# A change to a kernel

A Trainium2 kernel in raw Bass. Each change is traced through the code before it is run; then its result is given, and at the end why.

## The inputs

From the reference program:

~~~python
kernel_name = 'mk_perceiver_d1_seqx_r2_b5b8dc'
~~~

The reference program's inputs, by name, type and shape:

~~~text
x: float32 [2, 128, 2048]
ctx_4096: float32 [2, 2048, 2048]
L0_xattn_x1_scale: float32 [1]
L0_xattn_x1_zp: float32 [1]
L0_xattn_x2_scale: float32 [1]
L0_xattn_x2_zp: float32 [1]
L0_attn_Wq: float32 [2048, 2048]
L0_attn_Wkv: float32 [2048, 128]
L0_attn_Wo: float32 [2048, 2048]
L0_ffn_qweight: int32 [256, 2048]
L0_ffn_qzeros: int32 [16, 256]
L0_ffn_scales: float32 [16, 2048]
L0_ffn_bias: float32 [2048]
~~~

## The kernel

This version passes the check below. Parts that the changes do not touch are left out, as marked.

~~~python
import numpy as np
import concourse.bass as bass
from concourse import mybir
from contextlib import ExitStack
F32 = mybir.dt.float32
F32R = mybir.dt.float32r
BF16 = mybir.dt.bfloat16
U8 = mybir.dt.uint8
U16 = mybir.dt.uint16
I32 = mybir.dt.int32
ALU = mybir.AluOpType
ACT = mybir.ActivationFunctionType
AXX = mybir.AxisListType.X
P = 128
B = 2
D = 2048
KT = D // P
CH = 512
NCH = D // CH
HEADS = 32
DH = D // HEADS
GRP = 4
PAIRS = KT // GRP
UNITS = B * GRP
EPS = 1e-5
QSHIFT = 128.0
MASKED = -3.0e38
# ... lines 28 to 31 left out
GROUPSIZE = 128
QROWS = D * BITS // 32
HALVES = QROWS // P
PACK = 32 // BITS
# ... lines 36 to 39 left out
CBLK = 32
W_Q, W_O, W_F, W_END = 0, 16, 32, 48
USED = list(range(W_O + 3)) + [W_O + 4, W_O + 3] + list(range(W_O + 5, W_END))
# ... lines 43 to 48 left out
def slopes():
    start = 2.0 ** (-2.0 ** (-(np.log2(HEADS) - 3)))
    return [float(np.float32(start ** (i + 1))) for i in range(HEADS)]
def perceiver(nc, x, ctx_in, s1, z1, s2, z2, wq, wkv, wo, qweight, qzeros, scales, bias, out):
# ... lines 53 to 56 left out
    with ExitStack() as ec:
        def sb(name, shape, dt):
            return ec.enter_context(nc.sbuf_tensor(name, shape, dt))
        def sem(name):
            return ec.enter_context(nc.semaphore(name))
        resid = sb("resid", [P, B, D], F32)
        work = sb("work", [P, B, D], F32)
# ... lines 64 to 69 left out
        xt = sb("xt", [P, 2, KT, B * P], F32R)
        xt_hi, xt_lo = xt[:, 0], xt[:, 1]
# ... lines 72 to 77 left out
        scale = sb("scale", [P, HALVES, D], F32)
# ... lines 79 to 82 left out
            pass
        hd = sb("hd", [P, 2, KT, B * P], F32R)
        hd_hi, hd_lo = hd[:, 0], hd[:, 1]
        with nc.sbuf_tensor("q8", [P, Q8, D], U8) as q8:
# ... lines 87 to 103 stand in the diff
        group_sum = sb("group_sum", [P, B, P], F32)
        rsum = sb("rsum", [P, B * P], F32R)
        prm_row = sb("prm_row", [1, 4], F32)
        one_cols = sb("one_cols", [1, P], F32)
# ... lines 108 to 116 left out
        stats = sb("stats", [P, B, NCH, 6], F32)
# ... lines 118 to 126 left out
        row_no = sb("row_no", [P, 1], I32)
        lower_row = sb("lower_row", [P, 1], F32)
        sel_at = sb("sel_at", [P, 2, NCH], F32)
# ... lines 130 to 136 stand in the diff
        corr_up = work[:, 0].bitcast(F32R)
# ... lines 138 to 144 stand in the diff
        lo_slots = [w_lo[:, s] for s in range(RING)] + [xt_lo.rearrange("p k m -> p (k m)")[:, 0:D]]
        raw_slots = [raw[:, s] for s in range(RING)] + [raw_fifth[:]]
        ctx_slots = [raw[:, s] for s in range(RING)] + [ctx_more[:, s] for s in range(RING)]
        ctx_pair_slots = [t[:, s:s + 2] for t in (raw, ctx_more) for s in (0, 2)]
        bank = ec.enter_context(nc.psum_tensor("bank", [P, 8, CH], F32))
# ... lines 150 to 155 left out
        w_loaded = [sem(f"w_loaded{s}") for s in range(RING + 1)]
        packed_loaded = [sem(f"packed_loaded{h}") for h in range(HALVES)]
        scales_loaded = [sem(f"scales_loaded{h}") for h in range(HALVES)]
# ... lines 159 to 164 stand in the diff
        pool_step = sem("pool_step")
        kq_set = sem("kq_set")
        dve_step = sem("dve_step")
# ... lines 168 to 178 left out
        sel_rows = sem("sel_rows")
# ... lines 180 to 184 left out
        tr_done = sem("tr_done")
        hi_out = sem("hi_out")
        lo_out = sem("lo_out")
# ... lines 188 to 194 left out
        w_used = sem("w_used")
        q_done = sem("q_done")
        kv_done = sem("kv_done")
# ... lines 198 to 214 stand in the diff
        corr_set = sem("corr_set")
        corr_hi = sem("corr_hi")
        corr_split = sem("corr_split")
# ... lines 218 to 225 left out
        rs_out = sem("rs_out")
        o_done = sem("o_done")
        resid2 = sem("resid2")
# ... lines 229 to 240 stand in the diff
            return (1, 2, 3, 5)[g] if n == 1 else 4 * (n % B) + g
        def nibble_values(m, e):
            return nib_slots[m].bitcast(BF16).rearrange("p (n e) -> p n e", e=2)[:, :, e]
# ... lines 244 to 249 left out
        def slot_free(engine, w):
            if w >= RING:
                engine.wait_ge(w_used, USED.index(before_in_slot(w)) + 1)
        def attention_over(engine):
            engine.wait_ge(lo_out, 4 * B + UNITS)
        @block.sync
        def _(sp):
# ... lines 257 to 268 left out
            def load_granule(rows, base, w):
                slot_free(sp, w)
                n, kq = divmod(w - base, 4)
                sp.dma_start(raw_slots[slot_of(w)].rearrange("p (t n) -> p t n", t=4),
                             rows[:, 4 * kq:4 * kq + 4, n * CH:(n + 1) * CH]).then_inc(w_loaded[slot_of(w)], 16)
            for w in range(W_Q, W_O):
# ... lines 275 to 279 left out
                load_granule(wq_rows, W_Q, w)
                if w in (9, 13):
                    h = (w - 9) // 4
                    for i in range(GROUPS // HALVES):
                        g = h * (GROUPS // HALVES) + i
                        sp.dma_start(scale[i * PER_GROUP:(i + 1) * PER_GROUP, h, :],
                                     scales[g:g + 1, :].to_broadcast([PER_GROUP, D])).then_inc(scales_loaded[h], 16)
            for w in range(W_O, W_O + 12):
                load_granule(wo_rows, W_O, USED[w])
                if w == W_O + RING:
                    sp.wait_ge(corr_zero, 1)
                    for blk in range(3):
                        r = slice(CBLK * blk, CBLK * blk + GROUPS)
# ... lines 293 to 306 left out
            for b in range(B):
                for n in range(NCH):
                    c = slice(n * CH, (n + 1) * CH)
                    sp.wait_ge(final_set, NCH * b + n + 1)
                    sp.dma_start(out[b, :, c], resid[:, b, c]).then_inc(stored, 16)
            sp.wait_ge(stored, 16 * B * NCH)
        @block.gpsimd
        def _(pool):
            steps = [0]
            def link(ins):
                steps[0] += 1
                ins.then_inc(pool_step, 1)
                pool.wait_ge(pool_step, steps[0])
            nc.gpsimd.memset(one_cols[:], 1.0).then_inc(idents_set, 1)
            nc.gpsimd.memset(eps_col[:], EPS / 4).then_inc(eps_set, 1)
            link(nc.gpsimd.memset(ident16[:], 0.0))
            nc.gpsimd.affine_select(out=ident16[:], in_=ident16[:], compare_op=ALU.not_equal, fill=1.0, base=0,
                                    pattern=[[-1, P]], channel_multiplier=1).then_inc(idents_set, 1)
            nc.gpsimd.memset(ones16[:], 1.0).then_inc(idents_set, 1)
            link(nc.gpsimd.memset(ident[:], 0.0))
            nc.gpsimd.affine_select(out=ident[:], in_=ident[:], compare_op=ALU.not_equal, fill=1.0, base=0,
                                    pattern=[[-1, P]], channel_multiplier=1).then_inc(idents_set, 1)
            nc.gpsimd.iota(row_no[:], pattern=[[0, 1]], base=0, channel_multiplier=1).then_inc(sel_rows, 1)
            link(nc.gpsimd.memset(sel_at[:], 0.0))
            for part in range(2):
                for half in range(2):
                    link(nc.gpsimd.affine_select(out=sel_at[:, part], in_=sel_at[:, part], compare_op=ALU.not_equal,
# ... lines 334 to 343 stand in the diff
            link(nc.gpsimd.memset(part_lo[:], 0.0))
            link(nc.gpsimd.memset(part_lo[CBLK:2 * CBLK, 0:1], -1.0))
            nc.gpsimd.memset(part_lo[2 * CBLK:3 * CBLK, 1:2], -1.0).then_inc(masks_set, 1)
            pool.wait_ge(masks_set, 1)
            for w in range(2):
# ... lines 349 to 355 stand in the diff
        @block.scalar
        def _(act):
            def sqrt_of(n):
                b = n % B
                act.wait_ge(var_set, n + 1)
                nc.scalar.activation(sd2[:, b:b + 1], mv[:, b, 1:2], ACT.Sqrt, bias=eps_col[:],
                                     scale=0.25).then_inc(sd_set, 1)
            def round_ctx(i):
# ... lines 364 to 369 left out
                nc.scalar.activation(q8[:, i % Q8], ctx_slots[i % CTX_RING], ACT.Identity, bias=prm[:, 3:4],
                                     scale=inv[:, 2:3]).then_inc(ctx_q, 1)
            def quantise_rows(b):
                act.wait_ge(norm1, b + 1)
                nc.scalar.activation(a8[:, b], work[:, b, :], ACT.Identity, bias=prm[:, 1:2],
                                     scale=inv[:, 0:1]).then_inc(a8_set, 1)
            def upper(n, g):
                b = n % B
                to = xt_hi if n < B else hd_hi
                act.wait_ge(tr_done, 4 * n + g + 1)
                nc.scalar.activation(to[:, 4 * g:4 * g + 4, b * P:(b + 1) * P],
                                     bank[:, tr_bank(n, g), :].rearrange("p (t m) -> p t m", t=4),
                                     ACT.Copy).then_inc(hi_out, 1)
            def upper_w(i):
                w = USED[i]
                s = slot_of(w)
                act.wait_ge(w_loaded[s], arrivals(w))
# ... lines 387 to 408 stand in the diff
            def exps(u):
                act.wait_ge(mx_set, u + 1)
                prob = prob_slots[u % 3]
                for h in range(2 * PAIRS):
                    c = slice(h * P, (h + 1) * P)
# ... lines 414 to 429 stand in the diff
            act.wait_ge(eps_set, 1)
            nc.scalar.activation(warm[:], eps_col[:], ACT.Sqrt)
            sqrt_of(0)
# ... lines 433 to 457 left out
                upper(1, g)
            act.wait_ge(wkv_loaded, 16)
            act.wait_ge(at_done, B)
# ... lines 461 to 495 stand in the diff
                values = nib_slots[m]
                nc.scalar.activation(values.bitcast(BF16), values.bitcast(U16), ACT.Copy,
                                     bias=-8.0).then_inc(d8_set, 1)
# ... lines 499 to 502 left out
            nc.scalar.activation(corr_up, corr, ACT.Copy).then_inc(corr_hi, 1)
            for w in range(W_O + 13, W_O + 16):
                upper_w(w)
            def group_sums(b, groups):
                for g in groups:
                    rows = work[:, b, g * GROUPSIZE:(g + 1) * GROUPSIZE]
                    ins = nc.scalar.activation(rows, rows, ACT.Copy, accum_out=group_sum[:, b, g:g + 1])
                if g == GROUPS - 1:
                    ins.then_inc(rs_sum, 1)
                    act.wait_ge(rs_sum, b + 1)
                    nc.scalar.activation(sum_copies(b), sums_twice(b), ACT.Copy).then_inc(rs_rows, 1)
# ... lines 514 to 529 left out
        def _(dve):
            steps = [0]
            def link(ins):
                steps[0] += 1
                ins.then_inc(dve_step, 1)
                dve.wait_ge(dve_step, steps[0])
            def moments(b, ins):
                link(ins)
                nc.vector.bn_aggr(mv[:, b, :], stats[:, b].rearrange("p c s -> p (c s)")).then_inc(var_set, 1)
            def stats_of(b, n):
                return nc.vector.bn_stats(stats[:, b, n, :], resid[:, b, n * CH:(n + 1) * CH])
            def reciprocal_sd(n):
                b = n % B
                dve.wait_ge(var_set, n + 1)
                nc.vector.tensor_scalar(var4[:, b:b + 1], mv[:, b, 1:2], 0.25, EPS / 4, ALU.mult, ALU.add)
                dve.wait_ge(sd_set, n + 1)
                link(nc.vector.reciprocal(nt[:, 0:1], sd2[:, b:b + 1]))
                link(nc.vector.scalar_tensor_tensor(out=nt[:, 1:2], in0=nt[:, 0:1], scalar=var4[:, b:b + 1],
                                                    in1=sd2[:, b:b + 1], op0=ALU.mult, op1=ALU.add))
                link(nc.vector.reciprocal(rstd[:, b:b + 1], nt[:, 1:2]))
            def normalise(b):
                return nc.vector.tensor_scalar(work[:, b, :], resid[:, b, :], mv[:, b, 0:1], rstd[:, b:b + 1],
                                               ALU.subtract, ALU.mult)
            def remainder(n, g):
                b = n % B
                hi, lo = (xt_hi, xt_lo) if n < B else (hd_hi, hd_lo)
                dve.wait_ge(hi_out, 4 * n + g + 1 + (0 if n < B else UNITS))
                nc.vector.tensor_tensor(lo[:, 4 * g:4 * g + 4, b * P:(b + 1) * P],
                                        bank[:, tr_bank(n, g), :].rearrange("p (t m) -> p t m", t=4),
                                        hi[:, 4 * g:4 * g + 4, b * P:(b + 1) * P].bitcast(F32),
                                        ALU.subtract).then_inc(lo_out, 1)
            def remainder_w(i):
                s = slot_of(USED[i])
# ... lines 563 to 566 left out
            link(nc.vector.tensor_copy(prm[:], bank[:, 5, 0:4]))
            link(nc.vector.reciprocal(inv[:], prm[:]))
            link(nc.vector.tensor_scalar(dif[:], prm[:], -1.0, QSHIFT, ALU.mult, ALU.add))
            link(nc.vector.tensor_tensor(ss[:], prm[:, 0:1], prm[:, 2:3], ALU.mult))
            nc.vector.tensor_scalar(kdd[:], dif[:, 1:2], dif[:, 3:4], float(D), ALU.mult, ALU.mult).then_inc(prm_set, 1)
            def selector():
                dve.wait_ge(sel_rows, 2)
                link(nc.vector.tensor_scalar(row_no[:], row_no[:], 16, None, ALU.bitwise_and))
                nc.vector.tensor_scalar(lower_row[:], row_no[:], -1.0 / 16, None, ALU.mult)
                link(nc.vector.tensor_copy(dif_hi[:], dif[:, 1:2]))
                link(nc.vector.tensor_tensor(dif_lo[:], dif[:, 1:2], dif_hi[:].bitcast(F32), ALU.subtract))
                link(nc.vector.tensor_scalar(sel_col[:], sel_at[:, 1], dif_lo[:], None, ALU.mult))
                link(nc.vector.scalar_tensor_tensor(out=sel_col[:], in0=sel_at[:, 0], scalar=dif_hi[:].bitcast(F32),
                                                    in1=sel_col[:], op0=ALU.mult, op1=ALU.add))
                for n in range(NCH):
                    ins = nc.vector.tensor_scalar(sel[:, n, :], ones16[:], sel_col[:, n:n + 1], None, ALU.mult)
                ins.then_inc(sel_set, 1)
            def first_moments(b):
                dve.wait_ge(x_loaded[b], 16)
                for n in range(NCH):
# ... lines 587 to 591 left out
            def shift_first(b):
                dve.wait_ge(a8_set, b + 1)
                nc.vector.tensor_scalar(a16[:, b, :], a8[:, b, :], -QSHIFT, None, ALU.add, ALU.add,
                                        accum_out=rowsum[:, b:b + 1]).then_inc(a16_set, 1)
                dve.wait_ge(a16_set, b + 1)
            def add_row_term(b):
                link(nc.vector.tensor_scalar(rowterm[:, b:b + 1], rowsum[:, b:b + 1], dif[:, 3:4], kdd[:],
                                             ALU.mult, ALU.add))
                link(nc.vector.tensor_scalar(rowterm[:, b:b + 1], rowterm[:, b:b + 1], ss[:], None, ALU.mult))
                link(nc.vector.tensor_scalar(resid[:, b, :], resid[:, b, :], rowterm[:, b:b + 1], None, ALU.add))
# ... lines 602 to 607 left out
            def convert_ctx(i):
# ... lines 609 to 611 left out
                nc.vector.tensor_scalar(q16[:, i % 2], q8[:, i % Q8], -QSHIFT, None, ALU.add).then_inc(ctx_c, 1)
            def colsums(b):
                dve.wait_ge(ctx_mm, KT * (b + 1))
                link(nc.vector.tensor_copy(colsum_hi[:], bank[:, COLSUM_BANK[b], :]))
                nc.vector.scalar_tensor_tensor(out=colsum[:], in0=colsum_hi[:].bitcast(F32), scalar=lower_row[:],
                                               in1=bank[:, COLSUM_BANK[b], :], op0=ALU.mult,
                                               op1=ALU.add).then_inc(colsum_out, 1)
            def first_residual(b, n):
                c = slice(n * CH, (n + 1) * CH)
                dve.wait_ge(ctx_done, NCH * b + CTX_ORDER[b].index(n) + 1)
                nc.vector.scalar_tensor_tensor(out=resid[:, b, c], in0=bank[:, 4 * b + n, :], scalar=ss[:],
                                               in1=resid[:, b, c], op0=ALU.mult, op1=ALU.add).then_inc(resid1, 1)
            def first_stats(b, n):
                dve.wait_ge(resid1, NCH * b + CTX_ORDER[b].index(n) + 1)
# ... lines 626 to 677 left out
            for w in range(2, 4):
                remainder_w(w)
            dve.wait_ge(kv_hi_set, 1)
# ... lines 681 to 710 stand in the diff
                dve.wait_ge(score_out, u + 1)
                nc.vector.tensor_reduce(neg_mx[:, u % 2, :], prob_slots[u % 3].rearrange("p (h k) -> p h k", k=P), AXX,
                                        ALU.min).then_inc(mx_set, 1)
            def over_sum(u):
                dve.wait_ge(exp_done, u + 1)
                link(nc.vector.reciprocal(rden[:, u % 2, :], den[:, u % 2, :]))
# ... lines 717 to 738 stand in the diff
                remainder_w(4 * n + 3)
# ... lines 740 to 755 stand in the diff
                    dve.wait_ge(o_done, n + 1)
                else:
                    dve.wait_ge(w_used, USED.index(W_O + 4 * n + 3) + 1)
                nc.vector.tensor_tensor(resid[:, b, c], bank[:, O_BANK[n][b], :], resid[:, b, c],
                                        ALU.add).then_inc(resid2, 1)
                dve.wait_ge(resid2, B * n + b + 1)
                return stats_of(b, n)
            def nibbles(m):
                h, s = divmod(m, 4)
                dve.wait_ge(packed_loaded[h], 16)
                if m in (2, 4):
                    dve.wait_ge(tr_done, 4 * (m // 2 + 2))
                    dve.wait_ge(rs_sum, m // 2)
                elif m >= 3:
                    dve.wait_ge(f_lo_set, 2 * (m - 3) + 2)
                nc.vector.tensor_scalar(nib_slots[m].bitcast(I32), packed[:, h, :], BITS * s, 0x000F000F,
                                        ALU.logical_shift_right, ALU.bitwise_and).then_inc(nib_set, 1)
            def ffn_upper(j):
                m, e = divmod(j, 2)
                dve.wait_ge(d8_set, m + 1)
                slot_free(dve, W_F + j)
                nc.vector.tensor_tensor(hi_slots[slot_of(W_F + j)], nibble_values(m, e), scale_hi[:, m // 4, :],
                                        ALU.mult).then_inc(f_hi_set, 1)
            def ffn_lower(j):
                m, e = divmod(j, 2)
                nc.vector.tensor_tensor(lo_slots[slot_of(W_F + j)], nibble_values(m, e), scale[:, m // 4, :],
                                        ALU.mult).then_inc(f_lo_set, 1)
# ... lines 783 to 787 left out
            rows = slice(0, 3 * CBLK)
            zi = corr_z[rows, :].bitcast(I32)
            for j in range(PACK):
                ins = nc.vector.tensor_scalar(zi.rearrange("p (n j) -> p n j", j=PACK)[:, :, j], zraw[rows, :],
                                              BITS * j, 15, ALU.logical_shift_right, ALU.bitwise_and)
            link(ins)
            remainder_w(W_O + 8)
            link(nc.vector.tensor_scalar(corr_z[rows, :], zi, -1.0, 7.0, ALU.mult, ALU.add))
            remainder_w(W_O + 9)
            nc.vector.tensor_tensor(corr[rows, :], corr[rows, :], corr_z[rows, :], ALU.mult).then_inc(corr_set, 1)
# ... lines 798 to 803 left out
            nc.vector.scalar_tensor_tensor(out=corr_r[:], in0=corr_up.bitcast(F32), scalar=part_lo[:, 0:1],
                                           in1=corr, op0=ALU.mult, op1=ALU.add).then_inc(corr_split, 1)
# ... lines 806 to 830 left out
            for j in range(3, KT):
                ffn_upper(j)
                if j == 3:
                    dve.wait_ge(rs_done, 1)
                    nc.vector.tensor_copy(rsum_t.bitcast(F32R), bank[:, 7, 0:B * P]).then_inc(rs_set, 1)
                    dve.wait_ge(rs_set, 1)
                    nc.vector.scalar_tensor_tensor(out=rsum[:], in0=rsum_t, scalar=part_lo[:, 1:2],
                                                   in1=bank[:, 7, 0:B * P], op0=ALU.mult,
                                                   op1=ALU.add).then_inc(rs_out, 1)
# ... lines 840 to 842 left out
            for b in range(B):
                for n in range(NCH):
                    c = slice(n * CH, (n + 1) * CH)
                    dve.wait_ge(ffn_done, NCH * b + n + 1)
                    nc.vector.tensor_tensor(resid[:, b, c], bank[:, 4 * b + n, :], resid[:, b, c],
                                            ALU.add).then_inc(final_set, 1)
        @block.tensor
        def _(pe):
            mm = nc.tensor.matmul
# ... lines 852 to 858 left out
            def ctx_tile(b, k):
# ... lines 860 to 862 left out
                for n in range(NCH):
                    mm(bank[:, 4 * b + n, :], at[:, k, b * P:(b + 1) * P], q16[:, i % 2, n * CH:(n + 1) * CH],
# ... lines 865 to 867 left out
                for n in range(NCH):
                    r = P // NCH * n
                    ins = mm(bank[r:r + P // NCH, COLSUM_BANK[b], :], ones16[:, 0:P // NCH],
                             q16[:, i % 2, n * CH:(n + 1) * CH], start=start, stop=stop)
                ins.then_inc(ctx_mm, 1)
            def zero_point(b):
                pe.wait_ge(colsum_out, b + 1)
                for n in CTX_ORDER[b]:
                    mm(bank[:, 4 * b + n, :], sel[:, n, :], colsum[:], start=False,
                       stop=True).then_inc(ctx_done, 1)
            def transposes(n, tiles=range(KT)):
                b = n % B
                pe.wait_ge(norm_set, n + 1)
                for t in tiles:
                    g = t // 4
                    if n < B:
                        rows = work[:, b, :].rearrange("m (p t) -> m t p", t=KT)[:, t, :]
                    else:
                        h, r = divmod(t, PACK)
                        j = r // 2 + 4 * (r % 2)
                        rows = work[:, b, :].rearrange("m (h p j) -> m h j p", h=HALVES, j=PACK)[:, h, j, :]
                    if n == 0 and t == 12:
                        pe.wait_ge(lo_out, 1)
                    if n == 1 and t == 0:
                        pe.wait_ge(colsum_out, B)
                    ins = nc.tensor.transpose(bank[:, tr_bank(n, g), (t % 4) * P:(t % 4 + 1) * P], rows, ident[:])
                    if t % 4 == 3:
                        ins.then_inc(tr_done, 1)
            def three_products(out_bank, x_hi, x_lo, w, c, first, last):
                hi, lo = hi_slots[slot_of(w)], lo_slots[slot_of(w)]
                mm(bank[:, out_bank, :], x_hi, hi[:, c], start=first, stop=False)
                mm(bank[:, out_bank, :], x_hi, lo[:, c], start=False, stop=False)
                return mm(bank[:, out_bank, :], x_lo, hi[:, c], start=False, stop=last)
            def q_by_upper(w, b):
                pe.wait_ge(w_hi_set, w + 1)
                pe.wait_ge(lo_out, 4 * (b + 1))
                if b == 1:
                    pe.wait_ge(resid1, B * NCH)
# ... lines 906 to 912 stand in the diff
                    pe.wait_ge(w_lo_pool, w + 1)
                else:
# ... lines 915 to 921 stand in the diff
                elif k == KT - 1:
                    ins.then_inc(q_done, 1)
# ... lines 924 to 934 stand in the diff
                elif kq == 3:
                    ins.then_inc(q_done, 1)
            def keys_values():
                pe.wait_ge(kv_lo_set, 1)
                pe.wait_ge(lo_out, 8)
                pe.wait_ge(resid1, B * NCH)
# ... lines 941 to 1002 stand in the diff
                w = W_O + i
                pe.wait_ge(w_lo_set, USED.index(w) - 1)
# ... lines 1005 to 1014 stand in the diff
                for t in range(4):
                    k, m = 4 * kq + t, slice(b * P, (b + 1) * P)
                    ins = three_products(O_BANK[n][b], hd_hi[:, k, m], hd_lo[:, k, m], w, slice(t * CH, (t + 1) * CH),
                                         k == 0, k == KT - 1)
                if b == B - 1:
                    ins.then_inc(w_used, 1)
                elif kq == 3:
                    ins.then_inc(o_done, 1)
            def sums_transposed():
                pe.wait_ge(rs_rows, B)
                pe.wait_ge(lo_out, 4 * B + UNITS + 8)
                for b in range(B):
                    ins = nc.tensor.transpose(bank[:, 7, b * P:(b + 1) * P], group_sum[:, b, :], ident[:])
                ins.then_inc(rs_done, 1)
            def f_part(j, b, n, part):
                left, right = ((hd_hi, hi_slots), (hd_lo, hi_slots), (hd_hi, lo_slots))[part]
                return mm(bank[:, 4 * b + n, :], left[:, j, b * P:(b + 1) * P],
                          right[slot_of(W_F + j)][:, n * CH:(n + 1) * CH],
                          start=part == 0 and j == 0, stop=part == 2 and j == KT - 1)
            def f_by_upper(j, b, chunks=range(NCH)):
                pe.wait_ge(f_hi_set, j + 1)
                pe.wait_ge(lo_out, 4 * B + UNITS + 4 * (b + 1))
# ... lines 1037 to 1039 left out
            def f_by_lower(j, b, chunks=range(NCH)):
# ... lines 1041 to 1043 left out
                if b == B - 1 and n == NCH - 1:
                    ins.then_inc(w_used, 1)
            def f_granule(j, b, chunks=range(NCH)):
                f_by_upper(j, b, chunks)
                f_by_lower(j, b, chunks)
            def f_last_granule(b):
                pe.wait_ge(f_lo_set, KT)
                for n in range(NCH):
# ... lines 1052 to 1054 left out
            def correction():
                for b in range(B):
                    for n in range(NCH):
                        mm(bank[:, 4 * b + n, :], rsum[:, b * P:(b + 1) * P], corr_r[:, n * CH:(n + 1) * CH],
# ... lines 1059 to 1061 left out
            mm(bank[:, 5, 0:4], one_cols[:], prm_row[:], start=True, stop=True).then_inc(prm_spread, 1)
# ... lines 1063 to 1095 left out
            q_by_lower(3, 1)
            value_rows()
            for n in range(1, NCH):
                ua, ub = 2 * n - 2, 2 * n - 1
# ... lines 1100 to 1138 stand in the diff
            for i in range(6, 12):
                o_granule(i, 0)
                o_granule(i, 1)
            for i in range(12, 16):
# ... lines 1143 to 1152 left out
            f_granule(0, 1, range(NCH - 1))
            f_by_lower(2, 0)
            f_granule(1, 1, range(NCH - 1))
            sums_transposed()
            f_granule(2, 1, range(NCH - 1))
            pe.wait_ge(rs_out, 1)
            for j in range(3):
                f_granule(j, 1, range(NCH - 1, NCH))
# ... lines 1161 to 1185 left out
~~~

## The check

Each version is built for the chip and then run in the instruction-level simulator with its race detector on. The run must end, and the outputs must be finite and agree with the reference within bounds. A version can fail by a data race, a semaphore race, a deadlock, NaN or inf, wrong values, a read of memory that it has not written, or a refusal by the build. The simulator fills memory that was never written with NaN and refuses most reads of bytes that still belong to an earlier tile.

## Change 1, to the kernel above

~~~diff
--- before.py
+++ after.py
@@ -87,17 +87,19 @@
             pass
         with nc.sbuf_tensor("packed", [P, HALVES, D], I32) as packed:
             pass
-        qt = sb("qt", [P, B, PAIRS, P], F32)
+        qt = sb("qt", [P, B, CH], F32)
         prob_t = sb("prob_t", [P, 2, 2 * CH], F32)
-        sb("packed_end", [P, 2 * CH], F32)
+        k_rep = sb("k_rep", [P, B, 2, P], F32)
+        v_rep = sb("v_rep", [P, B, 4, DH], F32)
         with nc.sbuf_tensor("sel", [P, NCH, P], F32R) as sel, nc.sbuf_tensor("colsum_hi", [P, CH], F32R) as colsum_hi, \
                 nc.sbuf_tensor("colsum", [P, CH], F32R) as colsum:
             pass
         scale_hi = sb("scale_hi", [P, HALVES, D], BF16)
         kv_t = sb("kv_t", [P, B * P], F32)
-        k_t = sb("k_t", [P, B * P], F32)
+        sums_hi = sb("sums_hi", [P, B * P], F32)
         v_rows = sb("v_rows", [P, B, DH], F32)
-        kq = sb("kq", [P, P], F32)
+        slope = sb("slope", [P, GRP, 2], F32)
+        kv_scale = sb("kv_scale", [P, 1], F32)
         ident = sb("ident", [P, P], F32)
         ident16 = sb("ident16", [P, P], BF16)
         ones16 = sb("ones16", [P, P], BF16)
@@ -130,7 +132,8 @@
         sel_col = sb("sel_col", [P, NCH], F32)
         dif_hi = sb("dif_hi", [P, 1], F32R)
         dif_lo = sb("dif_lo", [P, 1], F32)
-        q_rows_at = [work[:, 0, 0:CH], work[:, 0, CH:2 * CH]]
+        kq = work[:, 0, 0:CH]
+        kq_mask = work[:, 0, CH:2 * CH]
         prob_slots = [work[:, 1, 0:D // 2], work[:, 1, D // 2:D], work[:, 0, D // 2:D]]
         corr = corr_rows[:]
         corr_z = nib_a[:]
@@ -138,7 +141,7 @@
         nib_slots = [nib_a[:], packed[:, 1], work[:, 0]] + [(nib_a[:], work[:, 1], work[:, 0])[m % 3]
                                                            for m in range(3, NPAIR)]
         zraw = kv_t[:].bitcast(I32)
-        rsum_t = k_t[:]
+        rsum_t = sums_hi[:]
         kv_hi_t = hd_hi.rearrange("p k m -> p (k m)")[:, 0:D]
         kv_lo_t = hd_hi.rearrange("p k m -> p (k m)")[:, D:2 * D]
         hi_slots = [w_hi[:, s] for s in range(RING)] + [xt_hi.rearrange("p k m -> p (k m)")[:, 0:D]]
@@ -159,6 +162,7 @@
         corr_loaded = sem("corr_loaded")
         bias_loaded = sem("bias_loaded")
         k_dup = sem("k_dup")
+        v_dup = sem("v_dup")
         stored = sem("stored")
         idents_set = sem("idents_set")
         eps_set = sem("eps_set")
@@ -198,17 +202,13 @@
         kv_out = sem("kv_out")
         vt_done = sem("vt_done")
         v_out = sem("v_out")
-        q_out = sem("q_out")
-        qt_done = sem("qt_done")
-        qt_out = sem("qt_out")
+        qt_set = sem("qt_set")
         score_done = sem("score_done")
         score_out = sem("score_out")
         mx_set = sem("mx_set")
         exp_done = sem("exp_done")
         prob_set = sem("prob_set")
-        pt_done = sem("pt_done")
-        pt_out_act = sem("pt_out_act")
-        pt_out_dve = sem("pt_out_dve")
+        prob_t_set = sem("prob_t_set")
         av_done = sem("av_done")
         masks_set = sem("masks_set")
         corr_zero = sem("corr_zero")
@@ -229,12 +229,17 @@
         ffn_done = sem("ffn_done")
         final_set = sem("final_set")
         block = ec.enter_context(nc.Block())
+        sl = slopes()
         COLSUM_BANK = (4, 3)
         CTX_ORDER = ((3, 0, 1, 2), (0, 1, 2, 3))
         AT_BANK = 6
-        Q_BANK = (0, 4)
-        QT_BANK, SCORE_BANK, PROB_BANK, HEADS_BANK = 1, 2, 5, 7
-        O_BANK = ((0, 4), (1, 2), (0, 4), (6, 7))
+        Q_BANK = ((0, 1), (2, 3), (0, 1), (2, 3))
+        KV_BANK = 7
+        BLOCK_BANK = 4
+        BLK = 32
+        O_BANK = ((0, 1), (2, 3), (0, 1), (6, 7))
+        def heads_at(b):
+            return bank[:, BLOCK_BANK:BLOCK_BANK + 4, (2 + b) * P:(3 + b) * P]
         def tr_bank(n, g):
             if n == 0:
                 return g % 3
@@ -334,10 +339,13 @@
                                                  fill=1.0, base=-(part + 16 * half), pattern=[[-P // NCH, NCH]],
                                                  channel_multiplier=1))
             nc.gpsimd.memset(sel_col[:], 0.0).then_inc(sel_rows, 1)
-            link(nc.gpsimd.iota(kv_t[:, P:2 * P].bitcast(I32), pattern=[[1, P]], base=0, channel_multiplier=-1))
-            link(nc.gpsimd.tensor_copy(kq[:], kv_t[:, P:2 * P].bitcast(I32)))
-            nc.gpsimd.affine_select(out=kq[:], in_=kq[:], compare_op=ALU.is_ge, fill=MASKED, base=0,
-                                    pattern=[[-1, P]], channel_multiplier=1).then_inc(kq_set, 1)
+            pool.wait_ge(sel_rows, 2)
+            for g in range(GRP):
+                for r in range(4):
+                    for e in range(2):
+                        link(nc.gpsimd.memset(slope[BLK * r:BLK * r + BLK, g, e:e + 1], -sl[8 * g + 2 * r + e]))
+            link(nc.gpsimd.memset(kv_scale[:], 1.0))
+            link(nc.gpsimd.memset(kv_scale[0:DH, :], -DH ** -0.5))
             link(nc.gpsimd.memset(group_sum[:], 0.0))
             for blk in range(2):
                 link(nc.gpsimd.memset(group_sum[:, :, CBLK * blk + GROUPS:CBLK * blk + GROUPS + 1], 1.0))
@@ -349,7 +357,16 @@
                 pool.wait_ge(w_hi_set, w + 1)
                 nc.gpsimd.tensor_tensor(lo_slots[w], raw_slots[w], hi_slots[w].bitcast(F32),
                                         ALU.subtract).then_inc(w_lo_pool, 1)
-            pool.wait_ge(k_dup, 2 * 16)
+            pool.wait_ge(tr_done, 8)
+            link(nc.gpsimd.iota(kq_mask.bitcast(I32).rearrange("p (i k) -> p i k", i=4), pattern=[[-BLK, 4], [1, P]],
+                                base=0, channel_multiplier=-1))
+            link(nc.gpsimd.tensor_copy(kq, kq_mask.bitcast(I32)))
+            for r in range(1, 4):
+                rows = slice(BLK * r, BLK * r + BLK)
+                link(nc.gpsimd.tensor_scalar(kq[rows], kq[rows], 1.0, float(BLK * r), ALU.mult, ALU.add))
+            link(nc.gpsimd.tensor_scalar(kq_mask, kq, 0.0, MASKED, ALU.is_gt, ALU.mult))
+            nc.gpsimd.tensor_tensor(kq, kq, kq_mask, ALU.add).then_inc(kq_set, 1)
+            pool.wait_ge(k_dup, 8 * 16)
             pool.wait_ge(w_used, USED.index(W_O - 1) + 1)
             link(nc.gpsimd.memset(zraw.bitcast(F32), 0.0))
             nc.gpsimd.memset(corr, 0.0).then_inc(corr_zero, 1)
@@ -387,22 +404,6 @@
                 if w < RING:
                     act.wait_ge(ctx_q, CTX_TILES - RING + w + 1)
                 nc.scalar.activation(hi_slots[s], raw_slots[s], ACT.Copy).then_inc(w_hi_set, 1)
-            def q_rows(u):
-                n, b = divmod(u, B)
-                if b == 0:
-                    act.wait_ge(q_done, n + 1)
-                else:
-                    act.wait_ge(w_used, USED.index(W_Q + 4 * n + 3) + 1)
-                if u >= 2:
-                    act.wait_ge(qt_done, u - 1)
-                nc.scalar.activation(q_rows_at[u % 2], bank[:, Q_BANK[u % B], :], ACT.Copy,
-                                     scale=-DH ** -0.5).then_inc(q_out, 1)
-            def q_t_out(u):
-                act.wait_ge(qt_done, u + 1)
-                if u >= 2:
-                    act.wait_ge(score_done, u - 1)
-                nc.scalar.activation(qt[:, u % B], bank[:, QT_BANK, :].rearrange("p (t m) -> p t m", t=4),
-                                     ACT.Copy).then_inc(qt_out, 1)
             def upper_scales(h):
                 act.wait_ge(scales_loaded[h], 16 * (GROUPS // HALVES))
                 nc.scalar.activation(scale_hi[:, h], scale[:, h], ACT.Copy).then_inc(scale_hi_set, 1)
@@ -414,16 +415,10 @@
                     ins = nc.scalar.activation(prob[:, c], prob[:, c], ACT.Exp, scale=-1.0,
                                                bias=neg_mx[:, u % 2, h:h + 1], accum_out=den[:, u % 2, h:h + 1])
                 ins.then_inc(exp_done, 1)
-            def probs_t_out(u):
-                act.wait_ge(pt_done, 2 * u + 1)
-                if u >= 2:
-                    act.wait_ge(av_done, u - 1)
-                nc.scalar.activation(prob_t[:, u % 2, 0:CH], bank[:, PROB_BANK, :], ACT.Copy).then_inc(pt_out_act, 1)
             def heads_hi(u):
                 g, b = divmod(u, B)
                 act.wait_ge(av_done, u + 1)
-                nc.scalar.activation(hd_hi[:, 4 * g:4 * g + 4, b * P:(b + 1) * P],
-                                     bank[:, HEADS_BANK, :].rearrange("p (t m) -> p t m", t=4),
+                nc.scalar.activation(hd_hi[:, 4 * g:4 * g + 4, b * P:(b + 1) * P], heads_at(b),
                                      ACT.Copy).then_inc(hi_out, 1)
             for i, p in enumerate((s1, z1, s2, z2)):
                 act.dma_start(prm_row[0:1, i:i + 1], p.unsqueeze(0)).then_inc(prm_loaded, 16)
@@ -461,35 +456,30 @@
             nc.scalar.activation(kv_hi_t, kv_raw[:], ACT.Copy).then_inc(kv_hi_set, 1)
             upper_w(4)
             upper_w(5)
-            q_rows(0)
             act.wait_ge(kv_out, 1)
-            for a in range(2):
-                act.dma_start(k_t[a * DH:(a + 1) * DH, :], kv_t[0:DH, :]).then_inc(k_dup, 16)
+            for i in range(4):
+                for c in range(2):
+                    act.dma_start(k_rep[BLK * i:BLK * i + BLK, :, c, :],
+                                  kv_t[BLK * c:BLK * c + BLK, :].rearrange("p (b k) -> p b k", b=B)).then_inc(k_dup, 16)
             upper_w(6)
-            q_rows(1)
+            act.wait_ge(v_out, 1)
+            for i in range(4):
+                for j in range(4):
+                    act.dma_start(v_rep[BLK * i:BLK * i + BLK, :, j, :],
+                                  v_rows[BLK * j:BLK * j + BLK]).then_inc(v_dup, 16)
             for n in range(1, NCH + 1):
                 ua, ub = 2 * n - 2, 2 * n - 1
-                if n >= 2:
-                    heads_hi(ua - 1)
-                q_t_out(ua)
                 upper_w(4 * n + 3)
-                q_t_out(ub)
                 exps(ua)
                 upper_w(4 * n + 4)
                 exps(ub)
-                probs_t_out(ua)
+                heads_hi(ua)
                 upper_w(4 * n + 5)
-                if n < NCH:
-                    q_rows(2 * n)
-                heads_hi(ua)
-                if n < NCH:
-                    q_rows(2 * n + 1)
-                probs_t_out(ub)
+                heads_hi(ub)
                 if n < NCH:
                     upper_w(4 * n + 6)
                 if n in (2, 3):
                     upper_scales(n - 2)
-            heads_hi(UNITS - 1)
             nc.scalar.activation(warm[:], eps_col[:], ACT.Sqrt)
             def less_eight(m):
                 act.wait_ge(nib_set, m + 1)
@@ -681,30 +671,42 @@
             nc.vector.tensor_tensor(kv_lo_t, kv_raw[:], kv_hi_t.bitcast(F32), ALU.subtract).then_inc(kv_lo_set, 1)
             remainder_w(4)
             remainder_w(5)
+            def q_blocks(u):
+                n, b = divmod(u, B)
+                if b == 0:
+                    dve.wait_ge(q_done, n + 1)
+                else:
+                    dve.wait_ge(w_used, USED.index(W_Q + 4 * n + 3) + 1)
+                if u >= 2:
+                    dve.wait_ge(score_done, u - 1)
+                nc.vector.transpose(qt[:, u % 2, :].rearrange("p (m r q) -> p r m q", m=4, r=4),
+                                    bank[:, Q_BANK[n][b], :].rearrange("p (r m d) -> p r m d", r=4, m=4)
+                                    ).then_inc(qt_set, 1)
+            q_blocks(0)
             dve.wait_ge(kv_done, 1)
             dve.wait_ge(masks_set, 1)
-            link(nc.vector.tensor_copy(kv_t[:], bank[:, HEADS_BANK, 0:B * P]))
-            nc.vector.tensor_tensor(kv_t[:], bank[:, HEADS_BANK, B * P:2 * B * P], kv_t[:], ALU.add).then_inc(kv_out, 1)
+            link(nc.vector.tensor_scalar(kv_t[:], bank[:, KV_BANK, 0:B * P], kv_scale[:], None, ALU.mult))
+            nc.vector.scalar_tensor_tensor(out=kv_t[:], in0=bank[:, KV_BANK, B * P:2 * B * P], scalar=kv_scale[:],
+                                           in1=kv_t[:], op0=ALU.mult, op1=ALU.add).then_inc(kv_out, 1)
+            q_blocks(1)
             dve.wait_ge(vt_done, 1)
-            nc.vector.tensor_copy(v_rows[:], bank[:, HEADS_BANK, B * P:B * P + B * DH].rearrange("p (b d) -> p b d", b=B)
+            nc.vector.tensor_copy(v_rows[:], bank[:, KV_BANK, B * P:B * P + B * DH].rearrange("p (b d) -> p b d", b=B)
                                   ).then_inc(v_out, 1)
             def lower_scales(h):
                 dve.wait_ge(scale_hi_set, h + 1)
                 nc.vector.tensor_tensor(scale[:, h], scale[:, h], scale_hi[:, h], ALU.subtract).then_inc(scale_set, 1)
-            sl = slopes()
             def biased_scores(u):
-                g = u // B
                 prob = prob_slots[u % 3]
                 dve.wait_ge(score_done, u + 1)
                 if u >= 3:
-                    dve.wait_ge(pt_done, 2 * (u - 2))
+                    dve.wait_ge(prob_t_set, u - 2)
                 if u == 0:
                     dve.wait_ge(kq_set, 1)
-                for r in range(2 * PAIRS):
-                    c = slice(r * P, (r + 1) * P)
-                    ins = nc.vector.scalar_tensor_tensor(out=prob[:, c], in0=kq[:], scalar=-sl[2 * PAIRS * g + r],
-                                                         in1=bank[:, SCORE_BANK + r % 2,
-                                                                  r // 2 * P:(r // 2 + 1) * P],
+                for e in range(2):
+                    ins = nc.vector.scalar_tensor_tensor(out=prob[:, e * CH:(e + 1) * CH].rearrange("p (i k) -> p i k", i=4),
+                                                         in0=kq.rearrange("p (i k) -> p i k", i=4),
+                                                         scalar=slope[:, u // B, e:e + 1],
+                                                         in1=bank[:, BLOCK_BANK:BLOCK_BANK + 4, e * P:(e + 1) * P],
                                                          op0=ALU.mult, op1=ALU.add)
                 ins.then_inc(score_out, 1)
             def maxima(u):
@@ -717,22 +719,19 @@
                 heads = prob_slots[u % 3].rearrange("p (h k) -> p h k", k=P)
                 nc.vector.tensor_tensor(heads, heads, rden[:, u % 2, :].unsqueeze(2).to_broadcast([P, 2 * PAIRS, P]),
                                         ALU.mult).then_inc(prob_set, 1)
-            def probs_t_out(u):
-                dve.wait_ge(pt_done, 2 * u + 2)
+            def prob_blocks(u):
+                dve.wait_ge(prob_set, u + 1)
                 if u >= 2:
                     dve.wait_ge(av_done, u - 1)
-                nc.vector.tensor_copy(prob_t[:, u % 2, CH:2 * CH], bank[:, PROB_BANK + 1, :]).then_inc(pt_out_dve, 1)
+                nc.vector.transpose(prob_t[:, u % 2, :], prob_slots[u % 3]).then_inc(prob_t_set, 1)
             def heads_lo(u):
                 g, b = divmod(u, B)
                 dve.wait_ge(hi_out, 4 * B + u + 1)
                 nc.vector.tensor_tensor(hd_lo[:, 4 * g:4 * g + 4, b * P:(b + 1) * P],
-                                        bank[:, HEADS_BANK, :].rearrange("p (t m) -> p t m", t=4),
-                                        hd_hi[:, 4 * g:4 * g + 4, b * P:(b + 1) * P].bitcast(F32),
+                                        heads_at(b), hd_hi[:, 4 * g:4 * g + 4, b * P:(b + 1) * P].bitcast(F32),
                                         ALU.subtract).then_inc(lo_out, 1)
             for n in range(1, NCH + 1):
                 ua, ub = 2 * n - 2, 2 * n - 1
-                if n >= 2:
-                    heads_lo(ua - 1)
                 remainder_w(4 * n + 2)
                 biased_scores(ua)
                 maxima(ua)
@@ -740,16 +739,19 @@
                 biased_scores(ub)
                 maxima(ub)
                 over_sum(ua)
+                prob_blocks(ua)
                 remainder_w(4 * n + 4)
-                probs_t_out(ua)
                 over_sum(ub)
+                prob_blocks(ub)
+                heads_lo(ua)
                 remainder_w(4 * n + 5)
-                heads_lo(ua)
-                probs_t_out(ub)
+                heads_lo(ub)
+                if n < NCH:
+                    q_blocks(2 * n)
+                    q_blocks(2 * n + 1)
                 if n == 3:
                     lower_scales(0)
             lower_scales(1)
-            heads_lo(UNITS - 1)
             def second_residual(n, b):
                 c = slice(n * CH, (n + 1) * CH)
                 if b == 0:
@@ -906,7 +908,7 @@
                 for x_part in (xt_hi, xt_lo):
                     for t in range(4):
                         k = 4 * (w - W_Q) + t
-                        mm(bank[:, Q_BANK[b], :], x_part[:, k, b * P:(b + 1) * P],
+                        mm(bank[:, Q_BANK[0][b], :], x_part[:, k, b * P:(b + 1) * P],
                            hi_slots[slot_of(w)][:, t * CH:(t + 1) * CH], start=k == 0 and x_part is xt_hi, stop=False)
             def q_by_lower(w, b):
                 if w < 2:
@@ -915,7 +917,7 @@
                     pe.wait_ge(w_lo_set, w - 1)
                 for t in range(4):
                     k = 4 * (w - W_Q) + t
-                    ins = mm(bank[:, Q_BANK[b], :], xt_hi[:, k, b * P:(b + 1) * P],
+                    ins = mm(bank[:, Q_BANK[0][b], :], xt_hi[:, k, b * P:(b + 1) * P],
                              lo_slots[slot_of(w)][:, t * CH:(t + 1) * CH], start=False, stop=k == KT - 1)
                 if b == B - 1:
                     ins.then_inc(w_used, 1)
@@ -924,11 +926,11 @@
             def q_granule(w, b):
                 n, kq = divmod(w - W_Q, 4)
                 pe.wait_ge(w_lo_set, w - 1)
-                if kq == 0:
-                    pe.wait_ge(q_out, B * (n - 1) + b + 1)
+                if kq == 0 and n >= 2:
+                    pe.wait_ge(qt_set, B * (n - 2) + b + 1)
                 for t in range(4):
                     k, m = 4 * kq + t, slice(b * P, (b + 1) * P)
-                    ins = three_products(Q_BANK[b], xt_hi[:, k, m], xt_lo[:, k, m], w, slice(t * CH, (t + 1) * CH),
+                    ins = three_products(Q_BANK[n][b], xt_hi[:, k, m], xt_lo[:, k, m], w, slice(t * CH, (t + 1) * CH),
                                          k == 0, k == KT - 1)
                 if b == B - 1:
                     ins.then_inc(w_used, 1)
@@ -941,62 +943,51 @@
                 for k in range(KT):
                     c = slice(k * P, (k + 1) * P)
                     if k > 0:
-                        mm(bank[:, HEADS_BANK, 0:B * P], kv_lo_t[:, c], xt_hi[:, k, :], start=False, stop=False)
-                    ins = mm(bank[:, HEADS_BANK, :], kv_hi_t[:, c], xt[:, :, k, :], start=k == 0, stop=k == KT - 1)
+                        mm(bank[:, KV_BANK, 0:B * P], kv_lo_t[:, c], xt_hi[:, k, :], start=False, stop=False)
+                    ins = mm(bank[:, KV_BANK, :], kv_hi_t[:, c], xt[:, :, k, :], start=k == 0, stop=k == KT - 1)
                     if k == 0:
-                        mm(bank[:, HEADS_BANK, 0:B * P], kv_lo_t[:, c], xt_hi[:, k, :], start=False, stop=False)
+                        mm(bank[:, KV_BANK, 0:B * P], kv_lo_t[:, c], xt_hi[:, k, :], start=False, stop=False)
                 ins.then_inc(kv_done, 1)
             def value_rows():
                 pe.wait_ge(kv_out, 1)
                 for b in range(B):
-                    ins = nc.tensor.transpose(bank[:, HEADS_BANK, B * P + b * DH:B * P + (b + 1) * DH],
+                    ins = nc.tensor.transpose(bank[:, KV_BANK, B * P + b * DH:B * P + (b + 1) * DH],
                                               kv_t[DH:P, b * P:(b + 1) * P], ident[DH:P, DH:P])
                 ins.then_inc(vt_done, 1)
-            def q_transposes(u):
-                pe.wait_ge(q_out, u + 1)
-                if u == 0:
-                    pe.wait_ge(lo_out, 4 * B)
-                else:
-                    pe.wait_ge(qt_out, u)
-                for t in range(4):
-                    ins = nc.tensor.transpose(bank[:, QT_BANK, t * P:(t + 1) * P],
-                                              q_rows_at[u % 2][:, t * P:(t + 1) * P], ident[:])
-                ins.then_inc(qt_done, 1)
             def scores(u):
                 b = u % B
-                pe.wait_ge(qt_out, u + 1)
+                heads = qt[:, u % B, :].rearrange("p (e c m) -> p e c m", e=2, c=2)
+                pe.wait_ge(qt_set, u + 1)
                 if u == 0:
-                    pe.wait_ge(k_dup, 2 * 16)
+                    pe.wait_ge(v_out, 1)
+                    pe.wait_ge(k_dup, 8 * 16)
                 else:
                     pe.wait_ge(score_out, u)
-                for t in range(PAIRS):
-                    for a in range(2):
-                        d = slice(a * DH, (a + 1) * DH)
-                        ins = mm(bank[:, SCORE_BANK + a, t * P:(t + 1) * P], qt[d, b, t, :],
-                                 k_t[d, b * P:(b + 1) * P], start=True, stop=True)
+                if b == 0 and u > 0:
+                    pe.wait_ge(lo_out, 4 * B + u)
+                for e in range(2):
+                    for c in range(2):
+                        for i in range(4):
+                            rows = slice(BLK * i, BLK * i + BLK)
+                            ins = mm(bank[:, BLOCK_BANK + i, e * P:(e + 1) * P], heads[rows, e, c],
+                                     k_rep[rows, b, c, :], start=c == 0, stop=c == 1)
                 ins.then_inc(score_done, 1)
-            def probs_t(u):
-                pe.wait_ge(prob_set, u + 1)
-                if u >= 1:
-                    pe.wait_ge(pt_out_act, u)
-                    pe.wait_ge(pt_out_dve, u)
-                for a in range(2):
-                    for t in range(PAIRS):
-                        h = a * PAIRS + t
-                        ins = nc.tensor.transpose(bank[:, PROB_BANK + a, t * P:(t + 1) * P],
-                                                  prob_slots[u % 3][:, h * P:(h + 1) * P], ident[:])
-                    ins.then_inc(pt_done, 1)
             def attend(u):
-                pe.wait_ge(pt_out_act, u + 1)
-                pe.wait_ge(pt_out_dve, u + 1)
+                b = u % B
+                probs = prob_t[:, u % 2, :].rearrange("p (e i j q) -> p e j i q", e=2, i=4, j=4)
+                pe.wait_ge(prob_t_set, u + 1)
                 if u == 0:
-                    pe.wait_ge(v_out, 1)
+                    pe.wait_ge(v_dup, 16 * 16)
+                if b == 0:
+                    pe.wait_ge(score_out, u + 2)
                 else:
                     pe.wait_ge(lo_out, 4 * B + u)
-                for a in range(2):
-                    ins = mm(bank[a * DH:(a + 1) * DH, HEADS_BANK, :], v_rows[:, u % B, :],
-                             prob_t[:, u % 2, :].rearrange("p (t a q) -> p a t q", t=PAIRS, a=2)[:, a],
-                             start=True, stop=True)
+                for j in range(4):
+                    for e in range(2):
+                        for r in range(4):
+                            rows = slice(BLK * r, BLK * r + BLK)
+                            ins = mm(bank[e * DH:(e + 1) * DH, BLOCK_BANK + r, (2 + b) * P:(3 + b) * P],
+                                     v_rep[rows, b, j, :], probs[rows, e, j], start=j == 0, stop=j == 3)
                 ins.then_inc(av_done, 1)
             def o_granule(i, b):
                 n, kq = divmod(i, 4)
@@ -1005,10 +996,9 @@
                 if n == 0:
                     pe.wait_ge(lo_out, 4 * B + B * kq + b + 1)
                     if kq == 0:
-                        pe.wait_ge(q_out, B * (NCH - 1) + b + 1)
+                        pe.wait_ge(qt_set, B * (NCH - 2) + b + 1)
                 elif kq == 0 and n == 1:
-                    pe.wait_ge(qt_out, UNITS)
-                    pe.wait_ge(score_out, UNITS)
+                    pe.wait_ge(qt_set, B * (NCH - 1) + b + 1)
                 elif kq == 0:
                     pe.wait_ge(lo_out, 4 * B + UNITS)
                     pe.wait_ge(resid2, B * (n - 2) + b + 1)
@@ -1100,39 +1090,32 @@
                 w = W_Q + 4 * n
                 q_granule(w, 0)
                 if n >= 2:
-                    attend(ua - 1)
-                q_transposes(ua)
+                    scores(ua)
                 q_granule(w, 1)
-                q_transposes(ub)
+                if n == 1:
+                    scores(ua)
                 q_granule(w + 1, 0)
-                scores(ua)
+                scores(ub)
                 q_granule(w + 1, 1)
-                scores(ub)
                 q_granule(w + 2, 0)
                 q_granule(w + 2, 1)
-                probs_t(ua)
+                attend(ua)
                 q_granule(w + 3, 0)
-                attend(ua)
+                attend(ub)
                 q_granule(w + 3, 1)
-                probs_t(ub)
             o_granule(0, 0)
-            attend(5)
-            q_transposes(6)
+            scores(6)
             o_granule(0, 1)
-            q_transposes(7)
             o_granule(1, 0)
-            scores(6)
+            scores(7)
             o_granule(1, 1)
-            scores(7)
             o_granule(2, 0)
             o_granule(2, 1)
-            probs_t(6)
+            attend(6)
             o_granule(4, 0)
-            attend(6)
+            attend(7)
             o_granule(4, 1)
-            probs_t(7)
             o_granule(3, 0)
-            attend(7)
             o_granule(5, 0)
             o_granule(3, 1)
             o_granule(5, 1)
~~~

### Trace

1. Hunks, in order.
- SBUF: `qt` becomes [P,B,CH]; `packed_end` gives way to `k_rep`, `v_rep`; `k_t` becomes `sums_hi`; `kq` moves into `work[:, 0]`; `slope`, `kv_scale` are new.
- Semaphores: `v_dup`, `qt_set`, `prob_t_set` come in; six q/qt/pt semaphores go.
- PSUM: Q banks (0,1),(2,3) alternate, KV is 7, scores and heads share 4 to 7, `O_BANK` changes.
- Pool: slopes, K scale and a blocked `kq`.
- ACT: copies of q and probabilities go; 8 K and 16 V replication DMAs come in.
- DVE: 32x32 transposes replace the PE ones; `biased_scores` is two instructions.
- PE: `scores` and `attend` use 32-row tiles; the loop is reordered.

2. Space. Old overlay over `packed`: 4 + 8 + 4 KiB. New: `qt` 2·512·4 = 4 KiB, `prob_t` 8 KiB, `k_rep` 2·2·128·4 = 2 KiB, `v_rep` 2·4·64·4 = 2 KiB. It is 16 KiB again, which is `packed`'s size. `sums_hi` equals `k_t`, and the 512-byte `kq` leaves. Nothing grows.

3. Does the q transpose give what `scores` reads? In `q_blocks` the input columns are (r m d), with head 2r+e, m = (e,c), 32 dims d. Each 32x32 block turns in place, so `qt[32i+d, (m r q)]` holds query 32i+q, head 2r+e, dim 32c+d. `heads[rows, e, c]` is [32, (r q)=128], and `k_rep[rows, b, c, :]` is K dims 32c to 32c+31 in every quadrant. Bank 4+i then holds partitions (r,q) by keys for query block i. The contraction over c=0,1 is the full 64 dims.

4. Bias. The iota gives k − 32i − p with p = 32r+q; adding 32r for r = 1..3 gives k − (32i+q). The mask is `is_gt` 0 times −3e38, then added; the old select kept q−k ≥ 0, the same set. `slope[32r.., g, e] = -sl[8g+2r+e]` matches head 8g+2r+e. The largest slope is 2^-0.25, so the masked product stays finite. The factor −1/8 moved from q to rows 0:64 of `kv_t`; V rows have 1.0.

5. Values. `prob` columns are (e i k). The transpose gives partition 32r+kk, columns (e i j q). `probs[rows, e, j]` is [32, i, q] against `v_rep[rows, b, j, :]` = `v_rows[32j+kk]`. The output is at partitions 64e, bank 4+r, so `heads_at(b)` yields tile r with feature 64e+d, as `hd_hi[:, 4g+r]` needs.

6. Could row tiles collide in a bank? The Trainium skill's PSUM page says different row tiles must not write one bank at once. In `scores` row tile i writes only `BLOCK_BANK + i`; in `attend` row tile r only `BLOCK_BANK + r`. In `attend` the two e halves are different quadrants.

7. Do the start flags clear an open group? In `scores`, e=0 runs c=0 and c=1 before e=1 starts in that bank. In `attend`, j=0 for e=0 clears quadrants 0,1 and for e=1 quadrants 2,3. The page's rule is bank × quadrant, so no sum loses its bits.

8. PE against readers in banks 4 to 7. scores(1) waits `score_out` 1. attend(0) waits `score_out` 2, so DVE has finished reading both units. attend(1) waits `lo_out` 9, after heads_lo(0), itself after `hi_out` 9. scores(2) waits `lo_out` 10, after heads_lo(1). For the last pair, scores(6) waits 14, attend(6) `score_out` 8, attend(7) `lo_out` 15. First use: bank 7 is read by `v_rows`, closed by `pe.wait_ge(v_out, 1)`; banks 4 and 5 by `resid1` 8 and `lo_out` 8 in `keys_values`. Bank 6's `AT_BANK` readers are in left-out lines.

9. Q and O banks. `q_by_upper(0, 1)` now starts bank 1 with `lo_out` 8 and `resid1` 8. Chunk 1 goes to 2,3 with no wait of its own: their residual and transpose readers are under those same counts. Chunk 2 waits `qt_set` 1 and 2, chunk 3 waits 3 and 4. o_granule(0,b) waits 5+b, which is the chunk 2 reading of banks 0,1; o_granule(4,b) waits 7+b for banks 2,3. Output chunk 3 on banks 6,7 waits `lo_out` 16.

10. Pool now writes `work[:, 0]` late. Is anything still reading it? `tr_done` 8 covers both transposes of `work`, and PE ran those behind `norm_set`. Probability slots start at column 1024 of `work[:, 0]`, so `kq` and `kq_mask` are clear of them. DVE reads `kq` only after `kq_set`, and `slope` and `kv_scale` are linked before `masks_set`. Chained Pool operations each pass through `link`.

11. DMA replication. K: 8·16 = 128, and both PE and Pool wait `8 * 16`. V: 16·16 = 256, waited before attend(0). Pool zeroes `kv_t` after 128 and after `w_used` of Q's last granule, which follows `value_rows` on PE. The old `q8` bytes under `k_rep`: `kv_out` comes from DVE, behind its conversions.

12. Slot reuse: q_blocks(2) waits `score_done` 1; prob_blocks(2) waits `av_done` 1; biased_scores(3) waits `prob_t_set` 1. All name the right previous user.

13. Deadlock, n=1. DVE: q_blocks(0) needs `q_done` 1, from q_by_lower(3,0), which needs remainders 2 and 3, already issued. q_blocks(1) needs `w_used` 4, from q_by_lower(3,1), printed before `value_rows`. Then remainder 6, biased(0) after q_granule(4,1). biased(1) needs scores(1) after q_granule(5,0), hence remainder 5, done. ACT exps(1) follows upper_w(8), loaded once granule 4 is used. heads_lo(0) needs attend(0), after granule 6, hence remainder 6. q_blocks(2) needs granule(7,0), before attend(1). No cycle.

14. Middle and last. n=2: scores(2) needs `qt_set` 3, issued after heads_lo(1), with granule(8,0) needing only remainder 8 and `qt_set` 1. n=4: attend(6) needs biased(7), which needs remainder 19 and scores(7) after o_granule(1,0). o_granule(4,0) needs `w_lo_set` 18, indices 2..19, all before it on DVE. o_granule(3,0) needs `lo_out` 15, and o_granule(3,1) needs 16 after attend(7). It drains.

15. Legality. The VectorE transpose takes both dims by 32; in `q_blocks` input is one PSUM fp32 operand and output SBUF. `scalar_tensor_tensor` has a single PSUM input. Tensor-engine row positions 0/32/64/96 are listed by the TensorE page, with outputs at 0 or 64. Pool touches only SBUF. Whether the builder takes the permuted 4-D transpose pattern is not stated by the Trainium skill; shapes agree on both sides, [128,4,4,32].

16. Weighing: no ordering or index fault emerged. The riskiest new access is attention output written into the banks that also hold scores, closed by `pe.wait_ge(score_out, u + 2)` and the `lo_out` waits. A build refusal of the rearranged transpose is the remaining doubt. A pass is expected.

Verdict before the run: it passes the check (chance of passing: 80 in 100).

### Result

The version passed the check. It also gave the right result on a Trainium2 chip.

## Why change 1 passed

A near version failed with a data race:

~~~text
PsumBankConflict: PSUM bank conflict (core 0): PE WRITE(bank) and the earlier DVE READ(bank) both use PSUM bank 7, partitions 0-31, and nothing orders them: the earlier instruction is DVE instruction #129 and engine PE is only synchronized with DVE instructions through #127.
Prior Instruction I-1007 : DVE TensorCopy wait:S[vt_done]>=1 out=[dt.float32@v_rows_set:[[128, 128], [1, 128]]] in=[dt.float32@bank_set+3840:[[4096, 128], [1, 128]]]  update:S[v_out]++1
[cut]
~~~

From that version to this one:

~~~diff
--- before.py
+++ after.py
@@ -746,8 +746,7 @@
                 heads_lo(ua)
                 remainder_w(4 * n + 5)
+                heads_lo(ub)
                 if n < NCH:
                     q_blocks(2 * n)
-                heads_lo(ub)
-                if n < NCH:
                     q_blocks(2 * n + 1)
                 if n == 3:
@@ -961,7 +960,10 @@
                 pe.wait_ge(qt_set, u + 1)
                 if u == 0:
+                    pe.wait_ge(v_out, 1)
                     pe.wait_ge(k_dup, 8 * 16)
                 else:
                     pe.wait_ge(score_out, u)
+                if b == 0 and u > 0:
+                    pe.wait_ge(lo_out, 4 * B + u)
                 for e in range(2):
                     for c in range(2):
@@ -977,6 +979,8 @@
                 if u == 0:
                     pe.wait_ge(v_dup, 16 * 16)
-                elif u >= 2:
-                    pe.wait_ge(lo_out, 4 * B + u - 1)
+                if b == 0:
+                    pe.wait_ge(score_out, u + 2)
+                else:
+                    pe.wait_ge(lo_out, 4 * B + u)
                 for j in range(4):
                     for e in range(2):
~~~

The easiest place to break is bank 7's first reuse. In this layout `KV_BANK = 7` and `BLOCK_BANK = 4`, so row tile 3 of `scores(0)` writes bank 7 across all partitions, while DVE may still be copying the transposed values out of it into `v_rows`. `pe.wait_ge(v_out, 1)` in `scores` makes PE wait for that copy.

The near version lacked that line. Its message names the DVE copy that waits for `vt_done` and updates `v_out`, reading `bank_set+3840`: 7·512 + 256, the value columns. The PE writer's id is cut; it is likely `scores(0)`. Its `k_dup` wait carries `kv_out` only, and #127 is likely that producer, with `q_blocks(1)` and then the copy, #129, behind it. The `v_dup` wait comes later, in `attend(0)`.

The kernel before the change wrote scores to banks 2 and 3, and `attend(0)` waited for `v_out` before reusing bank 7.

The rule is the PSUM page's: engines must be kept apart by bank and quadrant, even on disjoint columns; the message applies it. The same hunk's `pe.wait_ge(lo_out, 4 * B + u)` keeps later scores behind the readers of the heads in banks 4 to 7; a version without that wait alone was not run.

The trace in hindsight. The forecast was right. Step 8 decided it: it names bank 7's `v_rows` reader and closes it with `pe.wait_ge(v_out, 1)`, the line whose absence failed the near version. Recounted, its waits hold: `lo_out` 9, 10, 14 and 15, `score_out` 2 and 8.



The pass settles step 15's doubt that the build might refuse the rearranged VectorE transpose. Step 8 left bank 6's `AT_BANK` readers to unprinted lines. Step 11's "behind its conversions" and step 13's "loaded once granule 4 is used" also rest on left-out lines: the order of the conversion calls, `RING` and `slot_of`.

To carry over. When a change moves matmul outputs into PSUM banks that another engine used for something else, list the last reader of each bank by bank and quadrant, and find the wait that puts the first new write behind it, even where the columns differ.
